# A change to a kernel

A Trainium2 kernel in raw Bass. Each change is traced through the code before it is run; then its result is given, and at the end why.

## The inputs

From the reference program:

~~~python
kernel_name = 'mk_seq_preln_d1_jaxref_r8_c0f7f3'
~~~

The reference program's inputs, by name, type and shape:

~~~text
L0_attn_x: float32 [4, 512, 128]
L0_attn_W_rvk: float32 [384, 128]
L0_attn_W_out: float32 [128, 128]
L0_attn_time_decay: float32 [128]
L0_attn_time_first: float32 [128]
L0_ffn_Wqkv: float32 [6, 128, 3072]
L0_ffn_q_scale: float32 [6, 64]
L0_ffn_k_scale: float32 [6, 64]
L0_ffn_Wo: float32 [6, 1024, 128]
L0_ffn_ln_g: float32 [6, 128]
L0_ffn_ln_b: float32 [6, 128]
L0_ffn_W1: float32 [6, 128, 682]
L0_ffn_b1: float32 [6, 682]
L0_ffn_W2: float32 [6, 341, 128]
L0_ffn_b2: float32 [6, 128]
~~~

## The kernel

This version passes the check below. Parts that the changes do not touch are left out, as marked.

~~~python
from contextlib import ExitStack
import numpy as np
import concourse.bass as bass
from concourse import mybir
F32 = mybir.dt.float32
F32R = mybir.dt.float32r
BF16 = mybir.dt.bfloat16
I32 = mybir.dt.int32
ALU = mybir.AluOpType
ACT = mybir.ActivationFunctionType
AX = mybir.AxisListType
P = 128
BATCH, SEQ = 4, 512
DEPTH, HEADS, DH, WINDOW = 6, 16, 64, 32
INNER = HEADS * DH
NBLK = SEQ // P
NWIN = P // WINDOW
ITEMS = DEPTH * BATCH
BLOCKS = ITEMS * NBLK
CHUNK = 512
# ... lines 21 to 26 left out
HID = [P, P, DIM_INNER - 2 * P]
NHID = len(HID)
# ... lines 29 to 32 left out
def shape_constants():
    ident = np.eye(P, dtype=np.float32)
# ... lines 35 to 58 left out
    return {"ident": ident, "center": center, "rot": rot,
            "mask": np.ascontiguousarray(mask.astype(np.float32))}
def need(eng, sem, value, most=None):
    value = value if most is None else min(value, most)
    if value > 0:
        eng.wait_ge(sem, value)
# ... lines 65 to 72 left out
class SplitWeights:
# ... lines 74 to 86 left out
    def split(self, pool, layer, c):
        n = self.slot(layer, c)
        pool.wait_ge(self.raw_loaded[c % 2], 16 * (W_CHUNKS // 2) * layer + 16 * (c // 2 + 1))
        pool.tensor_scalar(self.hi[:, n, :], self.raw[:, c % 2, :], 1.0, 0.0, ALU.mult, ALU.add).then_inc(self.hi_ready, 1)
# ... lines 91 to 115 left out
def build(nc, x, w_rvk, w_out, time_decay, time_first, w_qkv, q_scale, k_scale, w_o, ln_g, ln_b,
          w_1, b_1, w_2, b_2, ident_in, center_in, rot_in, mask_in, out):
    x_res_dram = nc.dram_tensor("x_res_scratch", (P, BATCH, SEQ), F32, kind="Internal").ap()
    with ExitStack() as whole:
# ... lines 120 to 123 left out
        bank = [whole.enter_context(nc.psum_tensor(f"bank{i}", [P, 512], F32)) for i in range(6)]
        wide = whole.enter_context(nc.psum_tensor("wide", [P, 2, 512], F32))
        bank += [wide[:, 0, :], wide[:, 1, :]]
        ident = sb("ident", [P, P])
# ... lines 128 to 130 left out
        vecs = sb("vecs", [P, 2 * NHID + 3, DEPTH])
        B1_UP, B1_GATE, B2, LN_G, LN_B = 0, NHID, 2 * NHID, 2 * NHID + 1, 2 * NHID + 2
# ... lines 133 to 138 left out
        time_mixing(nc, weights, w_qkv, bank, x, w_rvk, w_out, time_decay, time_first, q_scale, k_scale,
                    ln_g, ln_b, b_1, b_2, ident_in, center_in, rot_in, mask_in, ident, center,
                    mean_col, x_state, vecs, qk_rows, rot, mask_bf, ident_bf, x_res_dram, late)
        transformer(nc, bank, wide, weights, w_qkv, q_scale, k_scale, w_o, w_1, w_2, ident, center, mean_col, x_state, vecs,
                    qk_rows, rot, mask_bf, ident_bf, (B1_UP, B1_GATE, B2, LN_G, LN_B), x_res_dram, out, late)
def time_mixing(nc, weights, w_qkv, bank, x, w_rvk, w_out, time_decay, time_first, q_scale, k_scale,
                ln_g, ln_b, b_1, b_2, ident_in, center_in, rot_in, mask_in, ident, center,
                mean_col, x_state, vecs, qk_rows, rot, mask_bf, ident_bf, x_res_dram, late):
    N_TABLE_LOADS = 2 + 2 * 3
    N_VEC = DEPTH * (2 * NHID + 3)
    with ExitStack() as ctx:
# ... lines 150 to 176 left out
        xn_ready, xt_ready, xt_evac, k_ready, v_ready, r_ready, k_evac, v_evac, er_ready = (
            sem(s) for s in ("xn_ready", "xt_ready", "xt_evac", "k_ready", "v_ready", "r_ready", "k_evac", "v_evac", "er_ready"))
# ... lines 179 to 197 left out
        def _(sp):
# ... lines 199 to 202 left out
            sp.dma_start(ident[:], ident_in).then_inc(loaded_w, 16)
# ... lines 204 to 216 left out
            for c, src in ((2 * NHID, b_2), (2 * NHID + 1, ln_g), (2 * NHID + 2, ln_b)):
                sp.dma_start(vec_rows[DEPTH * c:DEPTH * (c + 1), :], src).then_inc(loaded_v, 16)
            for part in range(2):
                for j in range(NHID):
                    lo, c = part * DIM_INNER + j * P, part * NHID + j
# ... lines 222 to 233 left out
        def _(pool):
            seq = Chain(pool, pool_seq)
            def newton(b):
# ... lines 237 to 240 left out
                for n in range(3):
                    seq(pool.tensor_tensor(s, v_, y, ALU.mult))
                    seq(pool.tensor_tensor(s, s, y, ALU.mult))
                    seq(pool.tensor_scalar(s, s, -0.5, 1.5, ALU.mult, ALU.add))
# ... lines 245 to 247 left out
            def numerator(b):
# ... lines 249 to 258 left out
                pool.tensor_tensor(num[:], f1a[:], f2v[:], ALU.add).then_inc(num_ready, 1)
# ... lines 260 to 268 left out
        def _(dve):
            seq = Chain(dve, dve_seq)
            def root(v_, y, s, w, signal=None):
                seq(dve.tensor_scalar(y.bitcast(I32), v_.bitcast(I32), -0.5, float(0x5F3759DF), ALU.mult, ALU.add))
                seq(dve.tensor_tensor(s, v_, y, ALU.mult))
                seq(dve.tensor_tensor(w, s, y, ALU.mult))
                seq(dve.scalar_tensor_tensor(s, w, -10.0 / 3.0, w, ALU.add, ALU.mult))
                seq(dve.scalar_tensor_tensor(y, s, 5.0, y, ALU.add, ALU.mult))
                seq(dve.tensor_tensor(s, v_, y, ALU.mult))
                seq(dve.scalar_tensor_tensor(w, s, -27.0 / 1024.0, y, ALU.mult, ALU.mult))
                last = dve.scalar_tensor_tensor(y, w, 9.0 / 16.0, y, ALU.add, ALU.mult)
# ... lines 280 to 292 left out
            def spread(lo, hi):
                seq(dve.tensor_scalar(var[:, lo:hi], mv[:, lo:hi, 1], EPS, None, ALU.add))
                root(var[:, lo:hi], rstd[:, lo:hi], root_s[:, lo:hi], root_w[:, lo:hi])
            def layer_norm(b):
                if not real(b):
                    return
                for j in range(b * NBLK, (b + 1) * NBLK):
                    dve.tensor_scalar(xn[:, j, :], x_nat[:, j, :], mv[:, j, 0:1],
                                      rstd[:, j:j + 1], ALU.subtract, ALU.mult).then_inc(xn_ready, 1)
            def scan_maximum(b):
# ... lines 303 to 306 left out
                dve.tensor_tensor_scan(pp[:, p, 1:], w_neg[:].to_broadcast([P, SEQ]), k_s[:, p],
                                       NEG_BIG, ALU.add, ALU.max).then_inc(pp_ready, 1)
                dve.wait_ge(pp_ready, b + 1)
                need(dve, e1_ready, b - 1)
                dve.scalar_tensor_tensor(xd[:, p], pp[:, p, 0:SEQ], w_neg[:], k_s[:, p], ALU.add,
                                         ALU.subtract).then_inc(xd_ready, 1)
                need(dve, f1_ready, b - 1)
                dve.scalar_tensor_tensor(yd[:, p], k_s[:, p], first[:], pp[:, p, 0:SEQ], ALU.add,
                                         ALU.subtract).then_inc(yd_ready, 1)
            def scan_state(b):
# ... lines 317 to 322 left out
                dve.tensor_tensor_scan(bb[:, p, 1:], e1[:, p], e2[:, p], 0.0, ALU.mult, ALU.add).then_inc(bb_ready, 1)
                dve.wait_ge(e2v_ready, b + 1)
                dve.tensor_tensor_scan(aa[:, p, 1:], e1[:, p], e2v[:], 0.0, ALU.mult, ALU.add).then_inc(aa_ready, 1)
            def weigh_output(b):
# ... lines 327 to 332 left out
                dve.tensor_tensor(den[:], f1b[:], f2[:, p], ALU.add).then_inc(den_ready, 1)
                dve.wait_ge(er_ready, b + 1)
                dve.wait_ge(den_ready, b + 1)
                dve.scalar_tensor_tensor(den[:], er[:, p], 1.0, den[:], ALU.add, ALU.mult).then_inc(den2_ready, 1)
# ... lines 337 to 343 left out
            def residual(b):
# ... lines 345 to 351 left out
                dve.tensor_tensor(x_res[:, p], bank[5][:], x_t[:, b], ALU.add).then_inc(res_ready, 1)
            def seed(b):
# ... lines 354 to 358 left out
                seq(dve.tensor_scalar(var2[:, p], bank[7][:, 0:NBLK], EPS, None, ALU.add))
                dve.tensor_scalar(rstd2[:, p].bitcast(I32), var2[:, p].bitcast(I32), -0.5, float(0x5F3759DF),
                                  ALU.mult, ALU.add).then_inc(seeded, 1)
# ... lines 362 to 397 left out
        def _(act):
            def take_x(b):
# ... lines 400 to 403 left out
                act.copy(xn_t[:, b % 2], bank[0][:]).then_inc(xt_evac, 1)
                act.wait_ge(xt_ready, 2 * b + 2)
                act.copy(x_turned(b), bank[1][:]).then_inc(xt_evac, 1)
            def take_k(b):
# ... lines 408 to 411 left out
                act.copy(k_s[:, b % 2], bank[2][:]).then_inc(k_evac, 1)
            def take_vr(b):
# ... lines 414 to 418 left out
                act.copy(v_s[:, b % 2], bank[3][:]).then_inc(v_evac, 1)
# ... lines 420 to 444 left out
            def take_centred(b):
# ... lines 446 to 451 left out
                act.copy(xc[:, p], bank[6][:]).then_inc(cen_evac, 1)
# ... lines 453 to 455 left out
            act.copy(w_rvk_t[:].rearrange("p j c -> p (j c)"), bank[7][:, 0:3 * P]).then_inc(w_t_evac, 1)
# ... lines 457 to 464 left out
            act.copy(w_out_t, bank[7][:, 3 * P:4 * P]).then_inc(w_t_evac, 1)
            act.copy(ident_bf[:], ident[:]).then_inc(bf_ready, 1)
            act.wait_ge(loaded_t, 16 * N_TABLE_LOADS)
            act.copy(mask_bf[:].rearrange("p a c -> p (a c)"), mask_f[:].rearrange("p a c -> p (a c)")).then_inc(bf_ready, 1)
# ... lines 469 to 475 left out
            act.copy(vecs[:].rearrange("p c l -> p (c l)"), bank[1][:, 0:N_VEC]).then_inc(v_copied, 1)
# ... lines 477 to 479 left out
        def _(pe):
            def turn_x(b):
                if not real(b):
                    return
                pe.wait_ge(xn_ready, 4 * b + 4)
                need(pe, xt_evac, 2 * b - 1)
                for j in range(NBLK):
                    mm = pe.transpose(bank[0][:, j * P:(j + 1) * P], xn[:, b * NBLK + j, :], ident[:])
                mm.then_inc(xt_ready, 1)
                pe.wait_ge(loaded_x[b], 16)
                need(pe, xt_evac, 2 * b)
                for j in range(NBLK):
                    mm = pe.transpose(bank[1][:, j * P:(j + 1) * P], x_nat[:, b * NBLK + j, :], ident[:])
                mm.then_inc(xt_ready, 1)
# ... lines 494 to 503 left out
            def centre(b):
# ... lines 505 to 512 left out
                for j in range(NBLK):
                    mm = pe.matmul(bank[7][:, j:j + 1], xsq[:, p, j * P:(j + 1) * P], mean_col[:], start=True, stop=True)
                mm.then_inc(st_ready, 1)
# ... lines 516 to 521 left out
            def widen(b):
# ... lines 523 to 525 left out
                for j in range(NBLK):
                    mm = pe.transpose(bank[7][:, j * P:(j + 1) * P],
                                      rstd2[:, b % 2, j:j + 1].to_broadcast([P, P]), ident[:])
                mm.then_inc(bc_ready, 1)
            pe.wait_ge(loaded_w, 32)
            for j in range(3):
                mm = pe.transpose(bank[7][:, j * P:(j + 1) * P], w_rvk_nat[:, j, :], ident[:])
            mm.then_inc(w_t_ready, 1)
# ... lines 534 to 539 left out
            pe.transpose(bank[7][:, 3 * P:4 * P], w_out_nat[:], ident[:]).then_inc(w_t_ready, 1)
# ... lines 541 to 548 left out
            pe.wait_ge(loaded_v, 16 * (3 + 2 * NHID))
            pe.transpose(bank[1][:, 0:N_VEC], vec_rows[:], ident[0:N_VEC, 0:N_VEC]).then_inc(v_turned, 1)
def transformer(nc, bank, wide, weights, w_qkv, q_scale, k_scale, w_o, w_1, w_2, ident, center, mean_col, x_state, vecs, qk_rows,
                rot, mask_bf, ident_bf, vec_at, x_res_dram, out, late):
    B1_UP, B1_GATE, B2, LN_G, LN_B = vec_at
    V0, Q0, Q1, K0, K1, V1 = range(6)
    QK_OF = {Q0: 0, Q1: 1, K0: 2, K1: 3}
    TAIL_STEPS = 10
    STEPS = BLOCKS + TAIL_STEPS
# ... lines 558 to 563 stand in the diff
        def sb(name, shape, dt=F32):
            return ctx.enter_context(nc.sbuf_tensor(name, shape, dt))
        def sem(name):
            return ctx.enter_context(nc.semaphore(name))
        def sems(name, n):
            return [sem(f"{name}{i}") for i in range(n)]
        xs = sb("xs", [P, SEQ])
        xs_hi, xs_lo = sb("xs_hi", [P, SEQ], F32R), sb("xs_lo", [P, SEQ], F32R)
        w_hi, w_lo, tables = weights.hi, weights.lo, weights.tables
        qk = sb("qk", [P, 2, QK_CHUNKS, CHUNK])
        qk_sin = sb("qk_sin", [P, SINES, CHUNK])
        squares = sb("squares", [P, 2, CHUNK])
# ... lines 576 to 580 left out
        probs = sb("probs", [P, 2, 2, 512])
# ... lines 582 to 587 left out
        w_2_s = sb("w_2_s", [P, NHID, P])
        w_1_hi, w_1_lo = sb("w_1_hi", [P, 2 * NHID, P], F32R), sb("w_1_lo", [P, 2 * NHID, P], F32R)
        xn_hi, xn_lo = sb("xn_hi", [P, SEQ], F32R), sb("xn_lo", [P, SEQ], F32R)
        x1, xs2, hidden = sb("x1", [P, 2, SEQ]), sb("xs2", [P, SEQ]), sb("hidden", [P, NHID, SEQ])
        xc = xn = sb("xc_xn", [P, SEQ])
        xsq = gated = sb("xsq_gated", [P, SEQ])
        x_res, o_nat = weights.raw[:, 0, :], weights.raw[:, 1, :].rearrange("p (j c) -> p j c", c=P)
        x_res_loaded, x1_full, out_turned, out_taken = sem("x_res_loaded"), sem("x1_full"), sem("out_turned"), sem("out_taken")
        out_stored = sem("out_stored")
# ... lines 597 to 599 left out
        projected, qk_turned, scored, p_turned = sems("projected", 6), sems("qk_turned", 4), sem("scored"), sems("p_turned", 2)
        weighed, o_turned, wo_done = sems("weighed", 2), sems("o_turned", 2), sem("wo_done")
        centred, var_done, rstd_wide = sem("centred"), sem("var_done"), sem("rstd_wide")
        gate_ready, up_ready, y_ready = sem("gate_ready"), sem("up_ready"), sem("y_ready")
        rotated, summed, rooted = sems("rotated", 4), sems("summed", 4), sem("rooted")
        maxed, shifted, inverted, o_normed = sems("maxed", 2), sems("shifted", 2), sems("inverted", 2), sems("o_normed", 2)
        x1_done, var_taken, xn_scaled = sem("x1_done"), sem("var_taken"), sem("xn_scaled")
        hidden_ready, x2_done = sem("hidden_ready"), sem("x2_done")
        dve_seq, constants_ready = sem("dve_seq"), sem("constants_ready")
        v_taken, squared, qk_taken = sems("v_taken", 2), sems("squared", 4), sems("qk_taken", 4)
        exp_done, p_taken, o_taken = sems("exp_done", 2), sems("p_taken", 2), sems("o_taken", 2)
        xs_copied, xs2_ready, cen_taken = sem("xs_copied"), sem("xs2_ready"), sem("cen_taken")
        xn_ready, gelu_done = sem("xn_ready"), sem("gelu_done")
        added, normed, xs_ready = sems("added", 4), sems("normed", 4), sem("xs_ready")
        raw_used, tables_ready = weights.raw_used, weights.tables_ready
        def live(g):
            return 0 <= g < BLOCKS
        def real(item):
            return 0 <= item < ITEMS
        def layer_of(item):
            return item // BATCH
        def last(item):
            return ITEMS - BATCH <= item < ITEMS
# ... lines 623 to 633 stand in the diff
            return bank[c % 2]
        block = ctx.enter_context(nc.Block())
        @block.sync
        def _(sp):
            def move_v(g):
                if not live(g):
                    return
                item, t = divmod(g, NBLK)
                sp.wait_ge(v_taken[0], g + 1)
                sp.wait_ge(v_taken[1], g + 1)
# ... lines 644 to 658 left out
                    return
                b = m % BATCH
                need(sp, x1_full, b)
                sp.wait_ge(w_1_split, 4 * DEPTH)
                if b == BATCH - 1:
                    sp.wait_ge(late.stored[1], 32)
                sp.dma_start(x_res, x_res_dram[:, b, :]).then_inc(x_res_loaded, 16)
            def store(m):
                if not last(m):
# ... lines 668 to 674 stand in the diff
                need(sp, scored, 2 * (step - 1), 2 * BLOCKS)
            for step in range(STEPS):
                item, t = divmod(step, NBLK)
                layer = layer_of(item + 1)
                if step == 1:
                    sp.wait_ge(late.res_ready, BATCH)
                    sp.dma_start(x_res_dram[:, BATCH - 1, :], late.x_res).then_inc(late.stored[1], 16)
                if item % BATCH == 0 and item < ITEMS and t == 2:
                    behind_scores(step)
# ... lines 684 to 710 left out
            sp.wait_ge(out_stored, 16 * BATCH)
        @block.gpsimd
        def _(pool):
# ... lines 714 to 720 left out
            def add(g, c):
                if not live(g):
                    return
                pool.wait_ge(rotated[c], g + 1)
                pool.tensor_tensor(qk[:, g % 2, c, :], qk[:, g % 2, c, :], qk_sin[:, (QK_CHUNKS * g + c) % SINES, :], ALU.add).then_inc(added[c], 1)
# ... lines 726 to 733 left out
            def split_xn(m):
# ... lines 735 to 737 left out
                pool.tensor_tensor(xn_lo[:], xn[:], xn_hi[:].bitcast(F32), ALU.subtract).then_inc(xn_ready, 1)
            def add_first_residual(m):
# ... lines 740 to 744 left out
                pool.tensor_tensor(x1[:, m % 2, :], x1[:, m % 2, :], x_res, ALU.add).then_inc(x1_full, 1)
            split_tokens(0, 0)
            split_tokens(0, 1)
            for step in range(STEPS):
# ... lines 749 to 753 left out
                def split_w_1(layer, part):
                    raw = weights.raw[:].rearrange("p a c -> p (a c)")[:, part * DIM_INNER:(part + 1) * DIM_INNER]
                    whole, j = (NHID - 1) * P, part * NHID
                    pieces = ((raw[:, 0:whole].rearrange("p (j c) -> p j c", c=P), slice(j, j + NHID - 1), slice(0, P)),
                              (raw[:, whole:].unsqueeze(1), slice(j + NHID - 1, j + NHID), slice(0, DIM_INNER - whole)))
                    pool.wait_ge(w_1_loaded, 16 * (layer + 1))
                    need(pool, up_ready, NHID * BATCH * layer)
                    for n, (src, tiles, cols) in enumerate(pieces):
                        count = 4 * layer + 2 * part + n + 1
                        pool.tensor_scalar(w_1_hi[:, tiles, cols], src, 1.0, 0.0, ALU.mult, ALU.add).then_inc(w_1_rounded, 1)
# ... lines 764 to 773 left out
                add(step - 1, 2)
                if opening:
                    split_weights(layer, K1)
                normalise(step - 1, 0)
                if item % BATCH == 1 and item < ITEMS and t >= 2:
                    split_w_1(layer, t - 2)
                if ending:
                    split_weights(layer + 1, Q1)
                add(step, 0)
# ... lines 783 to 791 stand in the diff
                    split_tokens(item + 1, 0)
                if t == 0 and item > 0:
                    split_tokens(item, 1)
                normalise(step - 1, 1)
                if t == 0:
                    add_first_residual(item - 2)
                add(step, 3)
                if middle and t == 0:
# ... lines 800 to 806 left out
        def _(dve):
# ... lines 808 to 810 left out
            for z in (w_1_hi, w_1_lo):
                for j in (NHID - 1, 2 * NHID - 1):
                    dve.tensor_scalar(z[:, j, HID[-1]:P], ident[:, HID[-1]:P], 0.0, 0.0, ALU.mult, ALU.add).then_inc(constants_ready, 1)
# ... lines 814 to 838 left out
            def sum_squares(g, c):
                if not live(g):
                    return
                dve.wait_ge(squared[c], g + 1)
                dve.tensor_reduce(norm2[:, c * HPC:(c + 1) * HPC],
                                  squares[:, c % 2, :].rearrange("p (h d) -> p h d", d=DH),
                                  AX.X, ALU.add).then_inc(summed[c], 1)
            def root(g):
# ... lines 847 to 853 left out
                if live(g):
                    for c in range(QK_CHUNKS):
                        dve.wait_ge(summed[c], g + 1)
# ... lines 857 to 862 left out
                seq(dve.tensor_scalar(y.bitcast(I32), x.bitcast(I32), -0.5, float(0x5F3759DF), ALU.mult, ALU.add))
                seq(dve.tensor_tensor(s, x, y, ALU.mult))
                seq(dve.tensor_tensor(w, s, y, ALU.mult))
                seq(dve.scalar_tensor_tensor(s, w, -10.0 / 3.0, w, ALU.add, ALU.mult))
                seq(dve.scalar_tensor_tensor(y, s, 5.0, y, ALU.add, ALU.mult))
                seq(dve.tensor_tensor(s, x, y, ALU.mult))
                seq(dve.scalar_tensor_tensor(w, s, -27.0 / 1024.0, y, ALU.mult, ALU.mult))
                dve.scalar_tensor_tensor(y, w, 9.0 / 16.0, y, ALU.add, ALU.mult).then_inc(rooted, 1)
# ... lines 871 to 876 left out
            def shift(g, r):
# ... lines 878 to 880 left out
                need(dve, p_turned[r], g - 1)
                dve.tensor_tensor(probs[:, g % 2, r, :].rearrange("p (s k) -> p s k", k=2 * WINDOW),
                                  bank[4 + r][:].rearrange("p (s k) -> p s k", k=2 * WINDOW),
                                  row_max[:, r, :].unsqueeze(2).to_broadcast([P, HPC, 2 * WINDOW]),
                                  ALU.subtract).then_inc(shifted[r], 1)
            def normalise(g, m):
# ... lines 887 to 893 left out
                dve.tensor_tensor(o[:, m, :, :, :], sums[:, :, :, 0:DH],
                                  row_sum[:, m, :, :].unsqueeze(3).to_broadcast([P, 2, 4, DH]),
                                  ALU.mult).then_inc(o_normed[m], 1)
            def residual(g):
# ... lines 898 to 902 left out
                dve.tensor_tensor(x1[:, item % 2, cols], bank[4][:, 0:P], batch_slot(item)[:, cols],
                                  ALU.add).then_inc(x1_done, 1)
            def late_residual():
                dve.wait_ge(late.o_ready, BATCH)
                dve.tensor_tensor(late.x_res, bank[5][:], late.x_t, ALU.add).then_inc(late.res_ready, 1)
            def late_var():
                dve.wait_ge(late.st_ready, BATCH)
                dve.tensor_scalar(norm2[:, NORMS:], bank[7][:, 0:NBLK], EPS, None, ALU.add).then_inc(late.seeded, 1)
# ... lines 911 to 914 left out
            def take_var(m):
# ... lines 916 to 918 left out
                dve.tensor_scalar(norm2[:, NORMS:], bank[4][:, 0:NBLK], EPS, None, ALU.add).then_inc(var_taken, 1)
            def scale_xn(m):
# ... lines 921 to 923 left out
                dve.wait_ge(cen_taken, 2 * (m + 1))
                need(dve, up_ready, NHID * m)
                dve.scalar_tensor_tensor(xn[:], xc[:], vecs[:, LN_G, layer_of(m):layer_of(m) + 1], bank[4][:],
                                         ALU.mult, ALU.mult).then_inc(xn_scaled, 1)
            def gate(m, j):
                if not real(m):
                    return
                n = HID[j]
                dve.wait_ge(gelu_done, NHID * m + j + 1)
                dve.wait_ge(up_ready, NHID * m + j + 1)
                need(dve, y_ready, m)
                dve.scalar_tensor_tensor(hidden[0:n, j, :], up_bank(m, j)[0:n, :],
                                         vecs[0:n, B1_UP + j, layer_of(m):layer_of(m) + 1],
                                         gated_of(m, j)[0:n, :], ALU.add, ALU.mult).then_inc(hidden_ready, 1)
            def finish_item(m):
                if not real(m):
                    return
                dve.wait_ge(y_ready, m + 1)
                dve.wait_ge(x1_done, NBLK * (m + 1))
                if last(m):
                    dve.wait_ge(x1_full, m % BATCH + 1)
                dve.scalar_tensor_tensor(batch_slot(m), bank[5][:], vecs[:, B2, layer_of(m):layer_of(m) + 1],
# ... lines 946 to 960 stand in the diff
                if step == 1:
                    late_state()
                maximum(step - 2, 0)
                maximum(step - 2, 1)
                shift(step - 2, 0)
                sum_squares(step, 0)
                shift(step - 2, 1)
                rotate(step, 2)
# ... lines 969 to 980 stand in the diff
                    late_var()
                normalise(step - 2, 0)
        @block.scalar
        def _(act):
            half = P // 2
            def shift_tokens(item, part):
                if not real(item):
                    return
                xb = batch_slot(item)
                lo, hi = part * SEQ // 2, (part + 1) * SEQ // 2
                before, lo1 = 3 * (2 * item + part), max(lo, 1)
                need(act, x2_done, item - BATCH + 1)
# ... lines 993 to 995 left out
                act.copy(xs[0:half, lo:hi], xb[0:half, lo:hi]).then_inc(xs_copied, 1)
                act.copy(xs[half:P, lo1:hi], xb[half:P, lo1 - 1:hi - 1]).then_inc(xs_copied, 1)
                act.wait_ge(xs_copied, before + 2)
                need(act, projected[V1], NBLK * (item - 1) + 2 * part + 2)
                act.copy(xs_hi[:, lo:hi], xs[:, lo:hi]).then_inc(xs_copied, 1)
            def take_v(g, n):
# ... lines 1002 to 1009 left out
                act.copy(v[:, t, 1, n * HPC:(n + 1) * HPC, 0:DH],
                         bank_of(c)[:].rearrange("p (h d) -> p h d", d=DH)).then_inc(v_taken[n], 1)
            def square(g, c):
# ... lines 1013 to 1015 left out
                need(act, summed[(c + 2) % 4], g + 1 if c >= 2 else g)
                act.activation(squares[:, c % 2, :], bank_of(Q0 + c)[:], ACT.Square).then_inc(squared[c], 1)
            def take_qk(g, c):
# ... lines 1019 to 1025 left out
                act.copy(dst, bank[2 + c % 2][:].rearrange("p (h d) -> p h d", d=P)).then_inc(qk_taken[c], 1)
            def exponentiate(g, r):
                if not live(g):
                    return
                act.wait_ge(shifted[r], g + 1)
                act.activation(probs[:, g % 2, r, :], probs[:, g % 2, r, :], ACT.Exp, scale=QK_SCALE).then_inc(exp_done[r], 1)
            def take_probs(g, r):
                if not live(g):
                    return
                act.wait_ge(p_turned[r], g + 1)
                need(act, weighed[1], 2 * g)
                act.copy(p_t[:, r, :, :], bank[2 + r][:].rearrange("p (s q) -> p s q", q=P)).then_inc(p_taken[r], 1)
            def take_o(g, m):
# ... lines 1039 to 1043 left out
                act.copy(dst[:, :, m, :, :],
                         bank[2 + m][:].rearrange("p (w a q) -> p w a q", w=2, q=WINDOW)).then_inc(o_taken[m], 1)
            def shift_tail(m):
                if not real(m):
                    return
                act.wait_ge(x1_done, NBLK * (m + 1))
                need(act, centred, m)
                act.copy(xs2[0:half, :], x1[0:half, m % 2, :]).then_inc(xs2_ready, 1)
                act.copy(xs2[half:P, 1:SEQ], x1[half:P, m % 2, 0:SEQ - 1]).then_inc(xs2_ready, 1)
            def take_centred(m):
# ... lines 1054 to 1061 stand in the diff
                act.wait_ge(late.cen_ready, BATCH)
                act.activation(late.xsq, bank[6][:], ACT.Square).then_inc(late.cen_evac, 1)
                act.copy(late.xc, bank[6][:]).then_inc(late.cen_evac, 1)
            def bias_xn(m):
                if not real(m):
                    return
                act.wait_ge(xn_scaled, m + 1)
                bias = vecs[:, LN_B, layer_of(m):layer_of(m) + 1]
                act.activation(xn_hi[:], xn[:], ACT.Identity, bias=bias).then_inc(xn_copied, 1)
                act.wait_ge(xn_copied, 2 * m + 1)
                act.activation(xn[:], xn[:], ACT.Identity, bias=bias).then_inc(xn_copied, 1)
            def gelu(m, j):
                if not real(m):
                    return
                n = HID[j]
                act.wait_ge(gate_ready, NHID * m + j + 1)
# ... lines 1078 to 1083 stand in the diff
                if not last(m):
# ... lines 1085 to 1112 stand in the diff
                if step == 0:
                    late_centred()
                take_o(step - 3, 1)
                exponentiate(step - 2, 0)
                take_qk(step - 1, 3)
                exponentiate(step - 2, 1)
                if t == 0 and item > 0:
                    shift_tokens(item, 1)
# ... lines 1121 to 1130 stand in the diff
        @block.tensor
        def _(pe):
            def lean(step, t):
                return 3 * NBLK <= step < BLOCKS and step % NBLK == t
            def project(g, c):
                if not live(g):
                    return
                item, t = divmod(g, NBLK)
                if t == 0:
# ... lines 1140 to 1144 left out
                if c == V0:
                    need(pe, squared[3], g)
                if c == Q0:
                    need(pe, v_taken[1], g)
                if c == Q1:
                    pe.wait_ge(v_taken[0], g + 1)
                if c >= K0:
                    pe.wait_ge(squared[c - 2 - Q0], g + 1)
# ... lines 1153 to 1162 left out
            def late_variance():
                pe.wait_ge(late.cen_evac, 2 * BATCH - 1)
                for j in range(NBLK):
                    mm = pe.matmul(bank[7][:, j:j + 1], late.xsq[:, j * P:(j + 1) * P], mean_col[:], start=True, stop=True)
                mm.then_inc(late.st_ready, 1)
            def late_widen():
                pe.wait_ge(late.seeded, BATCH)
                pe.wait_ge(rooted, 1)
                for j in range(NBLK):
                    mm = pe.transpose(bank[7][:, j * P:(j + 1) * P],
                                      rnorm[:, 0, NORMS + j:NORMS + j + 1].to_broadcast([P, P]), ident[:])
                mm.then_inc(late.bc_ready, 1)
            def turn_qk(g, c, before, value):
# ... lines 1176 to 1180 left out
                for j in range(4):
                    mm = pe.transpose(bank[2 + c % 2][:, j * P:(j + 1) * P],
                                      qk[:, g % 2, c, j * P:(j + 1) * P], ident[:])
                mm.then_inc(qk_turned[c], 1)
# ... lines 1185 to 1192 left out
            def score(g, step):
                if not live(g):
                    return
                item, t = divmod(step, NBLK)
                if not lean(step, 3):
                    for c in range(QK_CHUNKS):
                        pe.wait_ge(qk_taken[c], g + 1)
                    need(pe, x1_done, g - 1)
                    need(pe, shifted[0], g)
                    need(pe, shifted[1], g)
# ... lines 1203 to 1209 stand in the diff
                    need(pe, cen_taken, 2 * item, 2 * ITEMS)
                if t == 0:
                    need(pe, var_taken, item - 1, ITEMS)
                for h in range(4):
                    for r in range(2):
                        row = slice(DH * r, DH * (r + 1))
                        cuts = mask_cuts(step, 2 * h + r)
                        for part, cols in enumerate(map(slice, cuts, cuts[1:])):
                            pe.matmul(bank[4 + r][WINDOW * h:WINDOW * (h + 1), cols], ident_bf[row, DH * r:DH * r + WINDOW],
# ... lines 1219 to 1221 left out
                for s in range(2):
                    for place in range(NWIN):
                        w = 2 * (place % 2) + place // 2
                        col = (NWIN * s + place) * 2 * WINDOW
                        for h in range(4):
                            pair = 4 * s + h
                            for r in range(2):
                                row = slice(DH * r, DH * (r + 1))
                                mm = pe.matmul(bank[4 + r][WINDOW * h:WINDOW * (h + 1), col:col + 2 * WINDOW],
# ... lines 1231 to 1233 left out
                                if s == 1 and place == NWIN - 1 and h == 3:
                                    mm.then_inc(scored, 1)
            def turn_probs(g, r):
# ... lines 1237 to 1242 left out
                else:
                    need(pe, qk_taken[3], g + 2, BLOCKS)
                    if g + 2 > BLOCKS:
                        need(pe, o_taken[1], g)
                for j in range(4):
                    mm = pe.transpose(bank[2 + r][:, j * P:(j + 1) * P], probs[:, g % 2, r, j * P:(j + 1) * P], ident[:])
                mm.then_inc(p_turned[r], 1)
            def weigh(g, m):
# ... lines 1251 to 1253 left out
                if m == 0:
                    pe.wait_ge(p_taken[1], g + 1)
                    pe.wait_ge(v_moved[t], (16 if t == 0 else 32) * (item + 1))
                    if not lean(g + 2, 2):
                        pe.wait_ge(p_taken[0], g + 1)
                        need(pe, o_normed[1], g)
                    if g == 0:
                        pe.wait_ge(late.xl_ready, BATCH)
                else:
                    pe.wait_ge(o_normed[0], g + 1)
                for s in range(2):
                    for r in range(2):
                        quad = 2 * s + r
                        for h in range(4):
                            for w in range(2):
                                row = slice(2 * WINDOW * w, 2 * WINDOW * (w + 1))
                                mm = pe.matmul(wide[WINDOW * h:WINDOW * (h + 1), w, quad * (DH + 1):(quad + 1) * (DH + 1)],
                                               p_t[row, r, 2 * s + m, WINDOW * h:WINDOW * (h + 1)],
                                               v[row, t, m, 8 * s + 2 * h + r, :], start=True, stop=True)
                                if quad == 3 and h == 3:
                                    mm.then_inc(weighed[m], 1)
            def turn_o(g, m):
                if not live(g):
                    return
                if m == 1 or not lean(g + 3, 3):
                    pe.wait_ge(o_normed[m], g + 1)
                if m == 0 or not lean(g + 3, 2):
                    need(pe, qk_taken[m], g + 2, BLOCKS)
                if g + 2 > BLOCKS:
                    pe.wait_ge(p_taken[m], g + 1)
                for w in range(2):
                    for s in range(2):
                        mm = pe.transpose(bank[2 + m][:, (2 * w + s) * P:(2 * w + s + 1) * P],
                                          o[:, m, w, 2 * s:2 * s + 2, :].rearrange("p r d -> p (r d)"), ident[:])
                mm.then_inc(o_turned[m], 1)
            def merge_heads(g):
# ... lines 1290 to 1292 left out
                if not lean(g + 3, 2):
# ... lines 1294 to 1296 left out
                    need(pe, x1_done, g)
                need(pe, shifted[0], g + 2, BLOCKS)
                for p in range(PAIRS):
                    mm = pe.matmul(bank[4][:, 0:P], w_o_s[:, layer % 2, p, :], o_t[:, g % 2, p, :],
                                   start=(p == 0), stop=(p == PAIRS - 1))
                mm.then_inc(wo_done, 1)
            def centre(m):
                if not real(m):
                    return
                pe.wait_ge(xs2_ready, 2 * (m + 1))
# ... lines 1307 to 1313 stand in the diff
                    return
                pe.wait_ge(cen_taken, 2 * (m + 1))
                need(pe, x1_done, NBLK * (m + 1) + 1, BLOCKS)
                for j in range(NBLK):
                    mm = pe.matmul(bank[4][:, j:j + 1], xsq[:, j * P:(j + 1) * P], mean_col[:], start=True, stop=True)
                mm.then_inc(var_done, 1)
            def widen_rstd(m):
                if not real(m):
                    return
                g = NBLK * (m + 1) + NBLK - 1
                pe.wait_ge(rooted, root_count(g))
                for j in range(NBLK):
                    mm = pe.transpose(bank[4][:, j * P:(j + 1) * P],
                                      rnorm[:, g % 2, NORMS + j:NORMS + j + 1].to_broadcast([P, P]), ident[:])
                mm.then_inc(rstd_wide, 1)
            def expand(m, j):
                if not real(m):
                    return
# ... lines 1332 to 1344 stand in the diff
                sides = ((gate_bank(m, j), NHID + j, gate_ready), (up_bank(m, j), j, up_ready))
                def from_hi(dst, tile):
                    pe.matmul(dst[:], w_1_hi[:, tile, :], xn_hi[:], start=True, stop=False)
                    pe.matmul(dst[:], w_1_lo[:, tile, :], xn_hi[:], start=False, stop=False)
                def from_lo(dst, tile, signal):
                    pe.matmul(dst[:], w_1_hi[:, tile, :], xn_lo[:], start=False, stop=True).then_inc(signal, 1)
                if j == 0:
                    for dst, tile, signal in sides:
                        from_hi(dst, tile)
                    pe.wait_ge(xn_ready, m + 1)
                    for dst, tile, signal in sides:
                        from_lo(dst, tile, signal)
                else:
                    for dst, tile, signal in sides:
                        from_hi(dst, tile)
                        from_lo(dst, tile, signal)
            def contract(m):
                if not real(m):
                    return
# ... lines 1364 to 1369 stand in the diff
                    if m == ITEMS - 1:
                        pe.wait_ge(hidden_ready, NHID * m + j + 1)
                    mm = pe.matmul(bank[5][:], w_2_s[0:n, j, :], hidden[0:n, j, :], start=(j == 0), stop=(j == NHID - 1))
                mm.then_inc(y_ready, 1)
            def keep_busy(n):
                for _ in range(n):
                    pe.matmul(wide[:, 1, :], ident_bf[:], mask_bf[:, 1, :], start=True, stop=True)
            def turn_out(m):
                if not last(m):
                    return
# ... lines 1380 to 1405 stand in the diff
                turn_o(step - 3, 1)
                project(step, K0)
                if step == 0:
                    late_centre()
                project(step, K1)
                if step == 0:
                    late_variance()
                if step == 1:
# ... lines 1414 to 1428 stand in the diff
                if t == 3:
                    variance(item - 1)
                project(step, V1)
# ... lines 1432 to 1438 stand in the diff
        "L0_ffn_W1", "L0_ffn_b1", "L0_ffn_W2", "L0_ffn_b2"]
def kernel(**inputs):
    import numpy as _np
    import concourse.bacc as _bacc
    from concourse import mybir as _mybir
    from concourse.bass_utils import run_bass_kernel_spmd as _run
    nc = _bacc.Bacc("TRN2", target_bir_lowering=False, num_devices=1)
    arrays, args = {}, []
# ... lines 1447 to 1456 left out
~~~

## The check

Each version is built for the chip and then run in the instruction-level simulator with its race detector on. The run must end, and the outputs must be finite and agree with the reference within bounds. A version can fail by a data race, a semaphore race, a deadlock, NaN or inf, wrong values, a read of memory that it has not written, or a refusal by the build. The simulator fills memory that was never written with NaN and refuses most reads of bytes that still belong to an earlier tile. The race detector takes semaphore waits and drains, with what follows from them, as order. Queue order serves between TensorE's matmuls and transposes, except in the row-tile case below; on another engine it does not order a compute instruction's write after an earlier compute instruction's read, whatever the distance. It also counts as data races, when nothing orders them, two engines on one PSUM bank and 32-partition quadrant, reads included; two matmuls from different row tiles of one tiling mode into one bank and quadrant; and two Pool instructions in which different Q7 cores both read or both write the same 16 partitions, the cores being counted from each operand's start partition. A wait on an engine's compute instruction covers its earlier compute instructions. Most reads of SBUF or PSUM bytes last written under another tensor's name are refused, padding included.

## Change 1, to the kernel above

~~~diff
--- before.py
+++ after.py
@@ -558,6 +558,7 @@
     PAD = WINDOW
     NORMS = QK_CHUNKS * HPC
     N_CONST = 9
+    HELD = ITEMS - 2
     SINES = 3
     FIRST_SPLIT = 3 * NBLK
     with ExitStack() as ctx:
@@ -623,11 +624,21 @@
         def batch_slot(item):
             return x_state[:, item % BATCH, :]
         def gate_bank(m, j):
-            return bank[(5, 1, 3)[j]] if m == ITEMS - 1 else bank[5]
+            if m == HELD:
+                return bank[1]
+            return bank[(6, 1, 3)[j]] if m == ITEMS - 1 else bank[5]
         def up_bank(m, j):
+            if m == HELD:
+                return bank[0]
             return bank[(4, 0, 2)[j]] if m == ITEMS - 1 else bank[4]
         def gated_of(m, j):
+            if m == HELD and j > 0:
+                return probs[:, 0, j - 1, :]
             return xs2 if m == ITEMS - 1 and j == 1 else gated
+        def out_bank(m):
+            return bank[7] if m == HELD else bank[5]
+        def o_nat_of(b):
+            return squares[:, 0, :].rearrange("p (j c) -> p j c", c=P) if b == BATCH - 1 else o_nat
         def root_count(g):
             return g + 1 if live(g) else BLOCKS + 1
         def bank_of(c):
@@ -668,7 +679,7 @@
                     return
                 b = m % BATCH
                 sp.wait_ge(out_taken, b + 1)
-                sp.dma_start(out[b].rearrange("(j p) c -> p j c", p=P), o_nat).then_inc(out_stored, 16)
+                sp.dma_start(out[b].rearrange("(j p) c -> p j c", p=P), o_nat_of(b)).then_inc(out_stored, 16)
             load_w_o(0)
             load_w_2(0)
             def behind_scores(step):
@@ -783,9 +794,9 @@
                 if opening:
                     split_weights(layer, V1)
                 normalise(step - 1, 2)
-                add(step, 1)
                 if t == 0:
                     split_xn(item - 2)
+                add(step, 1)
                 if ending:
                     split_weights(layer + 1, K0)
                 if t == NBLK - 1:
@@ -946,15 +957,22 @@
                                          x1[:, m % 2, :], ALU.add, ALU.add).then_inc(x2_done, 1)
             for step in range(STEPS):
                 item, t = divmod(step, NBLK)
-                if t == 1:
+                held = item - 2 == HELD
+                if t == 1 and not held:
                     gate(item - 2, 1)
                 root(step - 1)
                 rotate(step, 0)
+                if step == BLOCKS + 4:
+                    gate(HELD, 2)
                 if t == 0:
                     scale_xn(item - 2)
-                if t == 1:
+                if step == BLOCKS + 4:
+                    finish_item(HELD)
+                if t == 1 and not held:
                     gate(item - 2, 2)
                 normalise(step - 3, 1)
+                if step == BLOCKS + 2:
+                    gate(HELD, 0)
                 rotate(step, 1)
                 if step == 0:
                     late_residual()
@@ -969,12 +987,14 @@
                 residual(step - 3)
                 sum_squares(step, 1)
                 rotate(step, 3)
-                if t == 0:
+                if t == 0 and not held:
                     gate(item - 2, 0)
+                if step == BLOCKS + 3:
+                    gate(HELD, 1)
                 if t == 3:
                     take_var(item - 1)
                 sum_squares(step, 2)
-                if t == 1:
+                if t == 1 and not held:
                     finish_item(item - 2)
                 sum_squares(step, 3)
                 if step == 0:
@@ -1054,8 +1074,11 @@
                 if not real(m):
                     return
                 act.wait_ge(centred, m + 1)
-                need(act, hidden_ready, NHID * m)
-                need(act, up_ready, NHID * m)
+                need(act, hidden_ready, NHID * m if m < ITEMS - 1 else NHID * HELD + 1)
+                if m < ITEMS - 1:
+                    need(act, up_ready, NHID * m)
+                else:
+                    act.wait_ge(xn_ready, m)
                 act.activation(xsq[:], bank[5][:], ACT.Square).then_inc(cen_taken, 1)
                 act.copy(xc[:], bank[5][:]).then_inc(cen_taken, 1)
             def late_centred():
@@ -1078,6 +1101,8 @@
                 if j == 0:
                     act.wait_ge(var_done, m + 1)
                 need(act, hidden_ready, NHID * m + j - (m == ITEMS - 1 and j > 0))
+                if m == HELD and j > 0:
+                    act.wait_ge(p_turned[j - 1], BLOCKS)
                 act.activation(gated_of(m, j)[0:n, :], gate_bank(m, j)[0:n, :], ACT.Gelu,
                                bias=vecs[0:n, B1_GATE + j, layer_of(m):layer_of(m) + 1]).then_inc(gelu_done, 1)
             def take_out(m):
@@ -1085,28 +1110,38 @@
                     return
                 b = m % BATCH
                 act.wait_ge(out_turned, b + 1)
-                need(act, out_stored, 16 * b)
-                act.copy(o_nat.rearrange("p j c -> p (j c)"), bank[5][:]).then_inc(out_taken, 1)
+                if b < BATCH - 1:
+                    need(act, out_stored, 16 * b)
+                else:
+                    act.wait_ge(summed[2], BLOCKS)
+                act.copy(o_nat_of(b).rearrange("p j c -> p (j c)"), out_bank(m)[:]).then_inc(out_taken, 1)
             act.wait_ge(constants_ready, N_CONST)
             shift_tokens(0, 0)
             shift_tokens(0, 1)
             for step in range(STEPS):
                 item, t = divmod(step, NBLK)
-                if t == 1:
+                held = item - 2 == HELD
+                if t == 1 and not held:
                     gelu(item - 2, 1)
                 if t == 2:
                     shift_tokens(item + 1, 0)
                 if t == 3:
                     shift_tail(item - 1)
+                if step == BLOCKS + 3:
+                    gelu(HELD, 1)
                 take_v(step, 0)
                 take_qk(step - 2, 0)
-                if t == 1:
+                if t == 1 and not held:
                     gelu(item - 2, 2)
+                if step == BLOCKS + 5:
+                    take_out(HELD)
                 take_qk(step - 2, 1)
                 if t == 0:
                     bias_xn(item - 2)
                 if t == 3:
                     take_centred(item - 1)
+                if step == BLOCKS + 3:
+                    gelu(HELD, 2)
                 square(step, 0)
                 take_o(step - 3, 0)
                 square(step, 1)
@@ -1121,10 +1156,12 @@
                 square(step, 2)
                 take_probs(step - 2, 0)
                 take_probs(step - 2, 1)
-                if t == 2:
+                if t == 2 and not held:
                     take_out(item - 2)
-                if t == 0:
+                if t == 0 and not held:
                     gelu(item - 2, 0)
+                if step == BLOCKS + 1:
+                    gelu(HELD, 0)
                 square(step, 3)
                 take_qk(step - 1, 2)
                 take_v(step, 1)
@@ -1203,7 +1240,7 @@
                 if t == 0:
                     need(pe, xn_scaled, item - 1, ITEMS)
                 if t == 1:
-                    need(pe, hidden_ready, NHID * (item - 1), NHID * ITEMS)
+                    need(pe, hidden_ready, NHID * (item - 1), NHID * HELD)
                 if t == 2:
                     need(pe, x2_done, item - 1, ITEMS)
                 if t == 3:
@@ -1307,7 +1344,7 @@
                 if not lean(NBLK * (m + 1) + 3, 3):
                     need(pe, shifted[1], NBLK * (m + 1) + 1, BLOCKS)
                     need(pe, x2_done, m, ITEMS)
-                need(pe, out_taken, m - (ITEMS - BATCH), BATCH)
+                need(pe, out_taken, m - (ITEMS - BATCH), BATCH - 2)
                 pe.matmul(bank[5][:], center[:], xs2[:], start=True, stop=True).then_inc(centred, 1)
             def variance(m):
                 if not real(m):
@@ -1332,13 +1369,19 @@
                 if j == 0:
                     pe.wait_ge(w_1_split, 4 * (layer_of(m) + 1))
                     pe.wait_ge(xn_copied, 2 * m + 1)
-                    need(pe, shifted[1], NBLK * (m + 2) - 1, BLOCKS)
-                    need(pe, x1_done, NBLK * (m + 2) - 2, BLOCKS)
+                    if m == HELD:
+                        pe.wait_ge(v_taken[1], BLOCKS)
+                        pe.wait_ge(squared[3], BLOCKS)
+                    elif m == ITEMS - 1:
+                        pe.wait_ge(o_normed[1], BLOCKS)
+                        pe.wait_ge(x1_done, BLOCKS)
+                    else:
+                        need(pe, shifted[1], NBLK * (m + 2) - 1, BLOCKS)
+                        need(pe, x1_done, NBLK * (m + 2) - 2, BLOCKS)
                 elif m < ITEMS - 1:
                     pe.wait_ge(hidden_ready, NHID * m + j)
                 elif j == 1:
-                    pe.wait_ge(v_taken[1], BLOCKS)
-                    pe.wait_ge(squared[3], BLOCKS)
+                    pe.wait_ge(hidden_ready, NHID * m)
                 else:
                     pe.wait_ge(o_taken[0], BLOCKS)
                     pe.wait_ge(o_taken[1], BLOCKS)
@@ -1364,6 +1407,9 @@
                 pe.wait_ge(w_2_loaded, 32 * (layer_of(m) + 1))
                 if m < ITEMS - 1:
                     pe.wait_ge(hidden_ready, NHID * (m + 1))
+                if m >= HELD:
+                    pe.wait_ge(cen_taken, 2 * ITEMS)
+                    need(pe, x2_done, m, HELD + 1)
                 need(pe, shifted[1], NBLK * (m + 2), BLOCKS)
                 for j in range(NHID):
                     n = HID[j]
@@ -1380,26 +1426,27 @@
                 pe.wait_ge(x2_done, m + 1)
                 need(pe, shifted[1], NBLK * (m + 2) + 1, BLOCKS)
                 for j in range(NBLK):
-                    mm = pe.transpose(bank[5][:, j * P:(j + 1) * P], batch_slot(m)[:, j * P:(j + 1) * P], ident[:])
+                    mm = pe.transpose(out_bank(m)[:, j * P:(j + 1) * P], batch_slot(m)[:, j * P:(j + 1) * P], ident[:])
                 mm.then_inc(out_turned, 1)
             for step in range(STEPS):
                 item, t = divmod(step, NBLK)
+                held = item - 2 == HELD
                 turn_qk(step - 2, 0, qk_taken[2], step - 1)
                 project(step, V0)
                 project(step, Q0)
-                if t == 1:
+                if t == 1 and not held:
                     expand(item - 2, 2)
-                if step == BLOCKS + 3:
-                    keep_busy(5)
                 if t == 3:
                     centre(item - 1)
                 if step == 0:
                     late_output()
                 weigh(step - 3, 1)
                 if step == BLOCKS + 4:
-                    keep_busy(8)
+                    expand(HELD, 2)
                 if t == 0:
                     widen_rstd(item - 2)
+                if step == BLOCKS + 4:
+                    contract(HELD)
                 project(step, Q1)
                 turn_o(step - 3, 0)
                 score(step - 2, step)
@@ -1414,15 +1461,17 @@
                     late_widen()
                 turn_qk(step - 1, 3, o_taken[1], step - 2)
                 merge_heads(step - 3)
-                if t == 1:
+                if step == BLOCKS + 2:
+                    expand(HELD, 1)
+                if step == BLOCKS + 5:
+                    turn_out(HELD)
+                if t == 1 and not held:
                     contract(item - 2)
                 turn_probs(step - 2, 0)
                 turn_probs(step - 2, 1)
-                if step == BLOCKS + 4:
-                    keep_busy(13)
-                if t == 0:
+                if t == 0 and not held:
                     expand(item - 2, 0)
-                if t == 2:
+                if t == 2 and not held:
                     turn_out(item - 2)
                 if step == BLOCKS + 3:
                     keep_busy(4)
@@ -1432,7 +1481,9 @@
                 turn_qk(step - 1, 2, p_taken[0], step - 1)
                 weigh(step - 2, 0)
                 turn_qk(step - 1, 1, p_taken[1], step - 1)
-                if t == 0:
+                if step == BLOCKS + 1:
+                    expand(HELD, 0)
+                if t == 0 and not held:
                     expand(item - 2, 1)
 _INS = ["L0_attn_x", "L0_attn_W_rvk", "L0_attn_W_out", "L0_attn_time_decay", "L0_attn_time_first",
         "L0_ffn_Wqkv", "L0_ffn_q_scale", "L0_ffn_k_scale", "L0_ffn_Wo", "L0_ffn_ln_g", "L0_ffn_ln_b",
~~~

### Trace

1. The hunks, in order.
- Names: HELD = 22. Item 22 gets gate bank 1, up bank 0, `gated_of` in `probs[:, 0, j-1, :]`, and out bank 7. Item 23's first gate bank goes from 5 to 6. `o_nat_of(3)` is `squares[:, 0, :]`.
- Sync: the `store` source follows `o_nat_of`.
- Pool: `split_xn` moves ahead of `add(step, 1)`.
- DVE: for item 22, `gate` 0, 1, 2 sit at steps 98, 99, 100, and `finish_item` at 100.
- ACT `take_centred`: for m = 23 the waits become hidden_ready 67 and xn_ready 23.
- ACT `gelu`: a p_turned wait for item 22, j > 0. `take_out`: new bank, buffer and wait.
- ACT loop: `gelu(22, 0..2)` at steps 97, 99, 99; `take_out(22)` at 101.
- PE `score`: the hidden_ready cap is 66. `centre`: the out_taken cap is 2.
- PE `expand`: new waits at j = 0 and for item 23, j = 1. `contract`: cen_taken and x2_done waits. `turn_out`: out bank.
- PE loop: `expand(22, 0)` at 97, `expand(22, 1)` at 98, `expand(22, 2)` and `contract(22)` at 100, `turn_out(22)` at 101; three keep_busy calls go.

2. Numbers. ITEMS = 24, BLOCKS = 96, STEPS = 106. Steps 96 to 99 have item = 24, so item-2 = 22 and `held` is true. Steps 100 to 103 have item-2 = 23. For every m below 22 `held` is false and the old placement stands on DVE, ACT and PE.

3. Pool order. Does `split_xn(item - 2)` ahead of `add(step, 1)` make a cycle at t = 0? `split_xn` depends on `bias_xn(item-2)`, which stands on ACT after `take_qk(step-2, 1)` and waits for xn_scaled. `scale_xn` waits for `widen_rstd`, which PE issues before `project(step, Q1)`. The turn of chunk 1 of the current block is `turn_qk(step - 1, 1, ...)` one step later. Nothing printed on that path needs the moved add; lines 735 to 736 are left out.

4. Banks 0 and 1 for item 22. `expand(22, 0)` at step 97 waits for v_taken[1] 96 and squared[3] 96. With `bank[c % 2]`, V1 is bank 1 and K1 is bank 0, and both last ACT reads are covered, with earlier ACT reads behind them. `expand(22, 1)` waits for `hidden_ready` 67, so `gate(22, 0)` has read bank 0, and that gate waited for gelu_done 67, so bank 1 is read too. `expand(22, 2)` waits for 68 in the same way. Closed by `pe.wait_ge(hidden_ready, NHID * m + j)`.

5. The gated copies in probs slot 0. Last users of slot 0 are block 94's; `act.wait_ge(p_turned[j - 1], BLOCKS)` requires turn 95 of that half, and TensorE matmuls complete in order, so turn 94 is past. The DVE shift of 94 precedes its exponent and its turn by semaphores. The slot was written, and gate reads only rows 0:n that gelu wrote.

6. `xsq_gated` and `xc_xn` for item 23. `take_centred(23)` overwrites xsq. Its reader `gate(22, 0)` is increment 67 of hidden_ready, exactly `NHID * HELD + 1`. Later item-22 gates read probs. xn is last read by `split_xn(22)`, and `act.wait_ge(xn_ready, m)` asks for 23, which is that increment. `expand(22, 1)` and `expand(22, 2)` read xn_hi and xn_lo, not xn; `scale_xn(23)` needs up_ready 69, so bias and split of item 23 come after them.

7. Bank 5. `centre(23)` at step 99 writes it. The old reader `take_out(21)` is out_taken 2: need(out_taken, min(3, 2)). Item 22's gate bank is no longer 5. `contract(22)` writes bank 5 after `pe.wait_ge(cen_taken, 2 * ITEMS)`, so after both item-23 centred reads. `contract(23)` needs x2_done 23, so `finish_item(22)` has read bank 5. The data order holds.

8. That same x2_done, as a question: does anything before `contract(22)` on the PE queue ask for it? In `centre(m)` the unchanged lines are `if not lean(NBLK * (m + 1) + 3, 3):` and under it `need(pe, x2_done, m, ITEMS)`. For m = 23 the argument is 4*24 + 3 = 99. `lean` is `3 * NBLK <= step < BLOCKS and ...`; 99 < 96 is false, so the body is taken. `need` waits for min(23, 24) = 23.

9. What makes x2_done 23? The increment is the last line of `finish_item`, one per real item: items 0 to 21 give 22, and the 23rd is `finish_item(22)`. `turn_out` asks for m+1 and `shift_tokens` for item-3, which agree with one per item. On DVE, `finish_item(22)` now stands only at step 100, since `t == 1 and not held` removes it from step 97. It begins with `dve.wait_ge(y_ready, m + 1)`, 23.

10. y_ready 23 is the increment of `contract(22)`. The PE loop calls `contract(HELD)` at step 100, and `t == 1 and not held` removes it from step 97. `centre(item - 1)` with item 24, t = 3 is step 99. The PE takes its waits in program order, so `centre(23)` at step 99 blocks all of step 100, `contract(22)` with it. The cycle is PE `centre(23)` → x2_done 23 → DVE `finish_item(22)` → y_ready 23 → PE `contract(22)`, behind `centre(23)`. Formerly both stood at step 97, ahead of `centre(23)`.

11. Could a left-out line break the cycle? Lines 1307 to 1313 stand in the diff, and the wait sits there as context. The out_taken wait beside it was capped, but the x2_done wait was not. No other printed line increments x2_done, and a semaphore does not rise while its producers wait. The cycle is independent of timing.

12. Other new waits before that point. `score` ends at step 97: there t = 1 asks for hidden_ready min(69, 66) = 66, met by item 21's gates; t = 2 and 3 are not live. On DVE `gate(22, 0)` at 98 follows gelu at ACT 97 and expand at PE 97, so no earlier cycle. `gate(22, 1)` at DVE 99 needs `expand(22, 1)` at PE 98 and gelu at ACT 99, which precedes `take_centred(23)`. `gelu(22, 2)` stands on ACT at step 99 after `take_centred(23)`, so it is stuck behind the same wait as well.

13. Places after the finding. `turn_out(22)` in bank 7 at step 101 comes after the last `normalise` reads at step 98; keep_busy at 99 writes the same bank from the same engine. `o_nat_of(3)` in squares slot 0 waits for summed[2] 96, the last reader of that slot. Item 23's gate bank 6 waits for o_normed[1] 96. None adds a fault.

14. Weighing. The buffer moves are all covered by printed waits. The uncapped `need(pe, x2_done, m, ITEMS)` in `centre(23)` asks for an event that is produced only behind it on its own queue. It is certain on every schedule, and no earlier race was found. The forecast is a hang at step 99.

Verdict before the run: it deadlocks (chance of passing: 3 in 100).

### Result

The version deadlocked.

~~~text
DeadlockException: Deadlock detected!
simulate(): machine quiescent with 16 timeline(s) still parked — deadlock:
  Core 0: PE waits for DVE, DVE waits for PE.
  Core 0: PE is stuck at I-40417 (EventSemaphore, just before kernel.py:1348): x2_done (Sem223
~~~

## Trying a fix

Steps 8 to 10 found this fault: the message's PE wait on `x2_done`, cut before its value, is `centre(23)` asking for 23, DVE being parked on PE. The repair must ask only for `finish_item(21)`, bank 5's last reader there: count 22, which is `HELD`.

~~~diff
--- before.py
+++ after.py
@@ -1344,5 +1344,5 @@
                 if not lean(NBLK * (m + 1) + 3, 3):
                     need(pe, shifted[1], NBLK * (m + 1) + 1, BLOCKS)
-                    need(pe, x2_done, m, ITEMS)
+                    need(pe, x2_done, m, HELD)
                 need(pe, out_taken, m - (ITEMS - BATCH), BATCH - 2)
                 pe.matmul(bank[5][:], center[:], xs2[:], start=True, stop=True).then_inc(centred, 1)
~~~

With the cap, `centre(23)` asks for 22, already due from `finish_item(21)`, so PE reaches `contract(22)`. Bank 5 stays guarded: its score reads by `shifted[1]`, `take_out(21)` by out_taken 2, and `contract(22)` by cen_taken 48. The risk is a fault that the hang hid at steps 99 to 102, in the moved gates, bank 7 or the left-out store and root lines. The printed waits cover those moves, so a pass is likely. Chance of passing: 85 in 100.

The patched version passed the check.

The patched version passed, so the lowered wait removes the hang; it was not run on a chip. This is a cure and gives up nothing. It adds no order: `turn_out(21)`, earlier on the same queue, already waits for x2_done 22. The try calls `finish_item(21)` "bank 5's last reader there"; that is false, since `take_out(21)` and `shift(95, 1)` read the bank later, guarded by out_taken 2 and shifted[1] 96.

## Why change 1 failed

The deciding rule comes from the code: a queue cannot pass a wait whose only producer depends on later work of the same queue. Before the change, `contract(22)` and `finish_item(22)` both stood at step 97, ahead of `centre(23)` at step 99, so the same wait could be met. A chip would hang too. The Trainium skill's page on debugging hangs lists unsatisfiable semaphore waits as a cause (not run).

The trace in hindsight. The forecast was right, and by the real cause. Steps 8 to 10 decided it, and they hold.

Step 10's cycle is real, but it need not show where DVE stood when the run stopped. DVE likely parks before `finish_item(22)`, in `take_var(23)` at step 99. That call likely waits for `variance(23)`, which PE issues after `centre(23)`. The wait lines of `take_var` are left out, and the message does not name DVE's wait.

Step 3 rested partly on left-out lines. The patched version keeps the moved `split_xn` and the buffer moves of steps 4 to 7 and 13, and it passed with them. The trace named no second fault, and none showed.

To carry over. When one item's work is moved later on one or more queues, recompute every remaining wait that names its completion semaphore, with the last item's numbers. Check that whatever the producer of the awaited count needs from the waiting queue still stands ahead of the wait there.
